# Expert-choice layer: ordering and bounds of the result scatters into the DRAM buffer and of the read-back

A Trainium2 kernel in Tile, reviewed for correctness before it was run.

## The reference

~~~python
import numpy as np
import jax
import jax.numpy as jnp
def _softmax(x, axis=-1):
    return jax.nn.softmax(x, axis=axis)
def _gelu(x):
    return jax.nn.gelu(x, approximate=True)
def _silu(x):
    return jax.nn.silu(x)
def _sigmoid(x):
    return jax.nn.sigmoid(x)
def _layernorm(x, axis=-1, eps=1e-05):
    m = jnp.mean(x, axis=axis, keepdims=True)
    v = jnp.var(x, axis=axis, keepdims=True)
    return (x - m) / jnp.sqrt(v + eps)
def _scatter_add(tgt, idx, src, axis=0):
    return tgt.at[idx].add(src)
def _segment_sum(src, seg, n):
    return jax.ops.segment_sum(src, seg, n)
kernel_name = 'mk_seq_postln_d2_jaxref_r4_4921a9'
def setup_inputs(seed: int=0):
    np.random.seed(seed)
    _w = jnp.asarray
    def _L0_attn_setup():
        import jax, jax.numpy as jnp
        import numpy as np
        B, L, D, NLAYERS, KCONV = (8, 512, 256, 3, 4)
        def _rmsnorm(x, w, eps=1e-06):
            return x * w * jax.lax.rsqrt(jnp.mean(x * x, axis=-1, keepdims=True) + eps)
        def _parallel_scan(a, b):
            a32 = a.astype(jnp.float32)
            b32 = b.astype(jnp.float32)
            log_A = jnp.cumsum(jnp.log(jnp.maximum(a32, 1e-07)), axis=1)
            log_A = jnp.maximum(log_A, -80.0)
            A = jnp.exp(log_A)
            h = A * jnp.cumsum(b32 * jnp.exp(-log_A), axis=1)
            return h.astype(a.dtype)
        def _rglru_layer(x, cw, cb, wrw, wrb, wiw, wib, la, wow, nw):
            Lx = x.shape[1]
            xp = jnp.pad(x, ((0, 0), (KCONV - 1, 0), (0, 0)))
            x_conv = cb + sum((xp[:, k:k + Lx, :] * cw[:, k] for k in range(KCONV)))
            r_t = jax.nn.sigmoid(x_conv @ wrw.T + wrb)
            i_t = jax.nn.sigmoid(x_conv @ wiw.T + wib)
            a_base = jax.nn.sigmoid(la.astype(jnp.float32)).astype(x.dtype)
            a_t = a_base ** (8.0 * r_t)
            b_t = jnp.sqrt(jnp.clip(1.0 - a_t * a_t, 1e-06, None)) * (i_t * x_conv)
            h = _parallel_scan(a_t, b_t)
            return _rmsnorm(h @ wow.T, nw)
        key = jax.random.key(seed)
        ks = jax.random.split(key, 8)
        inp = {'x': jax.random.normal(ks[0], (B, L, D), jnp.float32), 'conv_w': jax.random.normal(ks[1], (NLAYERS, D, KCONV), jnp.float32) * 0.02, 'conv_b': jnp.zeros((NLAYERS, D), jnp.float32), 'wr_w': jax.random.normal(ks[2], (NLAYERS, D, D), jnp.float32) * (1.0 / np.sqrt(D)), 'wr_b': jnp.zeros((NLAYERS, D), jnp.float32), 'wi_w': jax.random.normal(ks[3], (NLAYERS, D, D), jnp.float32) * (1.0 / np.sqrt(D)), 'wi_b': jnp.zeros((NLAYERS, D), jnp.float32), 'log_a': 3.0 + 0.1 * jax.random.normal(ks[4], (NLAYERS, D), jnp.float32), 'wo_w': jax.random.normal(ks[5], (NLAYERS, D, D), jnp.float32) * (1.0 / np.sqrt(D)), 'norm_w': jnp.ones((NLAYERS, D), jnp.float32), 'norm_out_w': jnp.ones((D,), jnp.float32)}
        return inp
    _L0_attn_in = _L0_attn_setup()
    def _L0_ffn_setup():
        import jax, jax.numpy as jnp
        import numpy as np
        key = jax.random.key(seed)
        k0, k1, k2, k3 = jax.random.split(key, 4)
        B, S, D, F, E = (8, 512, 256, 512, 8)
        x = jax.random.normal(k0, (B, S, D), dtype=jnp.float32)
        Wg = jax.random.normal(k1, (D, E), dtype=jnp.float32) * 0.02
        W1 = jax.random.normal(k2, (E, D, F), dtype=jnp.float32) * 0.02
        W2 = jax.random.normal(k3, (E, F, D), dtype=jnp.float32) * 0.02
        return {'x': x, 'Wg': Wg, 'W1': W1, 'W2': W2}
    _L0_ffn_in = _L0_ffn_setup()
    def _L1_attn_setup():
        import jax, jax.numpy as jnp
        import numpy as np
        B, S, E, H = (8, 256, 256, 16)
        EPS = 0.001
        key = jax.random.key(seed)
        ks = jax.random.split(key, 5)
        x = jax.random.normal(ks[0], (B, S, E), dtype=jnp.float32)
        Wq = jax.random.normal(ks[1], (E, E), dtype=jnp.float32) * 0.02
        Wk = jax.random.normal(ks[2], (E, E), dtype=jnp.float32) * 0.02
        Wv = jax.random.normal(ks[3], (E, E), dtype=jnp.float32) * 0.02
        rel_table = jax.random.normal(ks[4], (2 * S - 1, H), dtype=jnp.float32) * 0.02
        gamma = jnp.ones((E,), dtype=jnp.float32)
        beta = jnp.zeros((E,), dtype=jnp.float32)
        return {'x': x, 'Wq': Wq, 'Wk': Wk, 'Wv': Wv, 'rel_table': rel_table, 'gamma': gamma, 'beta': beta}
    _L1_attn_in = _L1_attn_setup()
    def _L1_ffn_setup():
        import jax, jax.numpy as jnp
        import numpy as np
        E = 16
        K = 4
        B, S, H, I = (4, 256, 256, 512)
        key = jax.random.key(seed)
        k0, k1, k2, k3 = jax.random.split(key, 4)
        scale = 0.02
        return {'hidden_states': jax.random.normal(k0, (B, S, H), jnp.float32), 'router_w': jax.random.normal(k1, (H, E), jnp.float32) * scale, 'router_b': jnp.zeros((E,), jnp.float32), 'w1': jax.random.normal(k2, (E, H, I), jnp.float32) * scale, 'b1': jnp.zeros((E, I), jnp.float32), 'w2': jax.random.normal(k3, (E, I, H), jnp.float32) * scale, 'b2': jnp.zeros((E, H), jnp.float32)}
    _L1_ffn_in = _L1_ffn_setup()
    _d = {'L0_attn_x': _L0_attn_in['x'], 'L0_attn_conv_w': _L0_attn_in['conv_w'], 'L0_attn_conv_b': _L0_attn_in['conv_b'], 'L0_attn_wr_w': _L0_attn_in['wr_w'], 'L0_attn_wr_b': _L0_attn_in['wr_b'], 'L0_attn_wi_w': _L0_attn_in['wi_w'], 'L0_attn_wi_b': _L0_attn_in['wi_b'], 'L0_attn_log_a': _L0_attn_in['log_a'], 'L0_attn_wo_w': _L0_attn_in['wo_w'], 'L0_attn_norm_w': _L0_attn_in['norm_w'], 'L0_attn_norm_out_w': _L0_attn_in['norm_out_w'], 'L0_ffn_Wg': _L0_ffn_in['Wg'], 'L0_ffn_W1': _L0_ffn_in['W1'], 'L0_ffn_W2': _L0_ffn_in['W2'], 'L1_attn_Wq': _L1_attn_in['Wq'], 'L1_attn_Wk': _L1_attn_in['Wk'], 'L1_attn_Wv': _L1_attn_in['Wv'], 'L1_attn_rel_table': _L1_attn_in['rel_table'], 'L1_attn_gamma': _L1_attn_in['gamma'], 'L1_attn_beta': _L1_attn_in['beta'], 'L1_ffn_router_w': _L1_ffn_in['router_w'], 'L1_ffn_router_b': _L1_ffn_in['router_b'], 'L1_ffn_w1': _L1_ffn_in['w1'], 'L1_ffn_b1': _L1_ffn_in['b1'], 'L1_ffn_w2': _L1_ffn_in['w2'], 'L1_ffn_b2': _L1_ffn_in['b2']}
    _x0 = _d['L0_attn_x']
    _d['L0_attn_x'] = jax.random.normal(jax.random.fold_in(jax.random.key(seed), 1), (8, 512, 256), dtype=_x0.dtype)
    del _x0
    return _d
def reference(L0_attn_x, L0_attn_conv_w, L0_attn_conv_b, L0_attn_wr_w, L0_attn_wr_b, L0_attn_wi_w, L0_attn_wi_b, L0_attn_log_a, L0_attn_wo_w, L0_attn_norm_w, L0_attn_norm_out_w, L0_ffn_Wg, L0_ffn_W1, L0_ffn_W2, L1_attn_Wq, L1_attn_Wk, L1_attn_Wv, L1_attn_rel_table, L1_attn_gamma, L1_attn_beta, L1_ffn_router_w, L1_ffn_router_b, L1_ffn_w1, L1_ffn_b1, L1_ffn_w2, L1_ffn_b2):
    def _L0_attn_ref(x, conv_w, conv_b, wr_w, wr_b, wi_w, wi_b, log_a, wo_w, norm_w, norm_out_w):
        import jax, jax.numpy as jnp
        import numpy as np
        B, L, D, NLAYERS, KCONV = (8, 512, 256, 3, 4)
        def _rmsnorm(x, w, eps=1e-06):
            return x * w * jax.lax.rsqrt(jnp.mean(x * x, axis=-1, keepdims=True) + eps)
        def _parallel_scan(a, b):
            a32 = a.astype(jnp.float32)
            b32 = b.astype(jnp.float32)
            log_A = jnp.cumsum(jnp.log(jnp.maximum(a32, 1e-07)), axis=1)
            log_A = jnp.maximum(log_A, -80.0)
            A = jnp.exp(log_A)
            h = A * jnp.cumsum(b32 * jnp.exp(-log_A), axis=1)
            return h.astype(a.dtype)
        def _rglru_layer(x, cw, cb, wrw, wrb, wiw, wib, la, wow, nw):
            Lx = x.shape[1]
            xp = jnp.pad(x, ((0, 0), (KCONV - 1, 0), (0, 0)))
            x_conv = cb + sum((xp[:, k:k + Lx, :] * cw[:, k] for k in range(KCONV)))
            r_t = jax.nn.sigmoid(x_conv @ wrw.T + wrb)
            i_t = jax.nn.sigmoid(x_conv @ wiw.T + wib)
            a_base = jax.nn.sigmoid(la.astype(jnp.float32)).astype(x.dtype)
            a_t = a_base ** (8.0 * r_t)
            b_t = jnp.sqrt(jnp.clip(1.0 - a_t * a_t, 1e-06, None)) * (i_t * x_conv)
            h = _parallel_scan(a_t, b_t)
            return _rmsnorm(h @ wow.T, nw)
        h = x
        for l in range(NLAYERS):
            h = _rglru_layer(h, conv_w[l], conv_b[l], wr_w[l], wr_b[l], wi_w[l], wi_b[l], log_a[l], wo_w[l], norm_w[l])
        return _rmsnorm(h, norm_out_w)
    def _L0_ffn_ref(x, Wg, W1, W2):
        import jax, jax.numpy as jnp
        import numpy as np
        B, S, D = x.shape
        E = Wg.shape[1]
        T = B * S
        cap = max(1, T // E)
        xt = x.reshape(T, D)
        logits = xt @ Wg
        probs = jax.nn.softmax(logits, axis=-1)
        pT = probs.T
        _, top_idx = jax.lax.top_k(pT, cap)
        sel = jnp.zeros((E, T), dtype=bool).at[jnp.arange(E)[:, None], top_idx].set(True)
        masked = jnp.where(sel, pT, -jnp.inf)
        assigned = sel.any(axis=0)
        tok2exp = jnp.where(assigned, jnp.argmax(masked, axis=0), jnp.argmax(pT, axis=0))
        weights = jnp.take_along_axis(probs, tok2exp[:, None], axis=1)[:, 0]
        out = jnp.zeros_like(xt)
        for e in range(E):
            gate = jnp.where(tok2exp == e, weights, 0.0)
            h = jax.nn.gelu(xt @ W1[e], approximate=False) @ W2[e]
            out = out + gate[:, None] * h
        return out.reshape(B, S, D)
    def _L1_attn_ref(x, Wq, Wk, Wv, rel_table, gamma, beta):
        import jax, jax.numpy as jnp
        import numpy as np
        B, S, E, H = (8, 256, 256, 16)
        EPS = 0.001
        b, s, e = x.shape
        h = rel_table.shape[1]
        scale = e ** (-0.5)
        def split_heads(t):
            return t.reshape(b, s, h, -1).transpose(0, 2, 1, 3)
        q = split_heads(x @ Wq)
        k = split_heads(x @ Wk)
        v = split_heads(x @ Wv)
        attn = jnp.einsum('bhqd,bhkd->bhqk', q, k) * scale
        attn = jax.nn.softmax(attn, axis=-1)
        r = jnp.arange(s)
        rel_index = jnp.clip(r[None, :] - r[:, None] + (s - 1), 0, 2 * s - 2)
        bias = rel_table[rel_index]
        bias = bias.reshape(-1).reshape(h, s, s)
        attn = attn + bias[None]
        out = jnp.einsum('bhqk,bhkd->bhqd', attn, v)
        out = out.transpose(0, 2, 1, 3).reshape(b, s, e)
        mu = jnp.mean(out, axis=-1, keepdims=True)
        var = jnp.var(out, axis=-1, keepdims=True)
        out = (out - mu) / jnp.sqrt(var + EPS) * gamma + beta
        return out
    def _L1_ffn_ref(hidden_states, router_w, router_b, w1, b1, w2, b2):
        import jax, jax.numpy as jnp
        import numpy as np
        E = 16
        K = 4
        B, S, H, I = (4, 256, 256, 512)
        b, s, h = hidden_states.shape
        logits = hidden_states @ router_w + router_b
        probs = jax.nn.softmax(logits, axis=-1)
        topw, topi = jax.lax.top_k(probs, K)
        topw = topw / jnp.sum(topw, axis=-1, keepdims=True)
        combine = jnp.sum(jax.nn.one_hot(topi, E, dtype=hidden_states.dtype) * topw[..., None], axis=2)
        x = hidden_states.reshape(b * s, h)
        c = combine.reshape(b * s, E)
        def body(acc, expert):
            w1e, b1e, w2e, b2e, ce = expert
            hmid = jax.nn.gelu(x @ w1e + b1e, approximate=False)
            return (acc + (hmid @ w2e + b2e) * ce[:, None], None)
        out, _ = jax.lax.scan(body, jnp.zeros_like(x), (w1, b1, w2, b2, c.T))
        return out.reshape(b, s, h)
    x = L0_attn_x
    x = _layernorm(x + _L0_attn_ref(x, L0_attn_conv_w, L0_attn_conv_b, L0_attn_wr_w, L0_attn_wr_b, L0_attn_wi_w, L0_attn_wi_b, L0_attn_log_a, L0_attn_wo_w, L0_attn_norm_w, L0_attn_norm_out_w), axis=-1)
    x = _layernorm(x + _L0_ffn_ref(x, L0_ffn_Wg, L0_ffn_W1, L0_ffn_W2), axis=-1)
    x = _layernorm(x + _L1_attn_ref(x, L1_attn_Wq, L1_attn_Wk, L1_attn_Wv, L1_attn_rel_table, L1_attn_gamma, L1_attn_beta), axis=-1)
    x = _layernorm(x + _L1_ffn_ref(x, L1_ffn_router_w, L1_ffn_router_b, L1_ffn_w1, L1_ffn_b1, L1_ffn_w2, L1_ffn_b2), axis=-1)
    return x
_drawn_inputs = setup_inputs
def setup_inputs(seed=0):
    import zlib
    import numpy as np
    out = dict(_drawn_inputs(seed))
    spreads = {'L0_attn_conv_b': (0.0, 0.1),
     'L0_attn_wr_b': (0.0, 0.1),
     'L0_attn_wi_b': (0.0, 0.1),
     'L0_attn_norm_w': (1.0, 0.2),
     'L0_attn_norm_out_w': (1.0, 0.2),
     'L1_attn_gamma': (1.0, 0.2),
     'L1_attn_beta': (0.0, 0.1),
     'L1_ffn_router_b': (0.0, 0.1),
     'L1_ffn_b1': (0.0, 0.601),
     'L1_ffn_b2': (0.0, 0.1)}
    factors = {'L0_ffn_Wg': 4.18,
     'L0_ffn_W1': 4.249,
     'L0_ffn_W2': 4.034,
     'L1_attn_Wq': 8.0,
     'L1_attn_Wk': 8.0}
    for name, (base, spread) in spreads.items():
        noise = np.random.default_rng([zlib.crc32(name.encode()), seed]).standard_normal(out[name].shape)
        drawn = base * np.exp(spread * noise) if base else spread * noise
        out[name] = jnp.asarray(drawn.astype(out[name].dtype))
    for name, factor in factors.items():
        out[name] = (out[name] * factor).astype(out[name].dtype)
    return out
~~~

## The kernel before

This version passed the check below.

Parts that the change does not touch are left out, as marked.

~~~python
import math
from contextlib import ExitStack
import numpy as np
import concourse.bass as bass
import concourse.tile as tile
from concourse import mybir
from concourse.masks import make_identity
F32 = mybir.dt.float32
I32 = mybir.dt.int32
AF = mybir.ActivationFunctionType
ALU = mybir.AluOpType
AX = mybir.AxisListType
PSUM = bass.MemoryType.PSUM
P = 128
B, S, D = 8, 512, 256
T = B * S
NC = T // P
DC = D // P
NL, KCONV = 3, 4
F = 512
FC = F // P
E0, E1, TOPK = 8, 16, 4
CAP = T // E0
H, HD, HP = 16, 16, 32
LN_EPS, RMS_EPS, ATT_EPS = 1e-5, 1e-6, 1e-3
LOG_LO, CUM_LO = math.log(1e-7), -80.0
CB, WRB, WIB, LA, NRM, NPAR = 4, 5, 6, 7, 8, 9
RW = D + E1 + 4
LT = T + P
NT0 = (T + E0 * (P - 1)) // P
NT1 = (T * TOPK + E1 * (P - 1)) // P
NW = 4
WPK = DC * F + FC * D + FC + E1
def layernorm(nc, pool, dst, src, n, eps, name):
    st = pool.tile([P, n, 6], F32, tag=f"ln_st{n}", name=f"st_{name}")
    mv = pool.tile([P, n, 2], F32, tag=f"ln_mv{n}", name=f"mv_{name}")
    rs = pool.tile([P, n], F32, tag=f"ln_rs{n}", name=f"rs_{name}")
    for c in range(n):
        nc.vector.bn_stats(st[:, c, :], src[:, c, :])
    for c in range(n):
        nc.vector.bn_aggr(mv[:, c, :], st[:, c, :])
    nc.scalar.activation(rs, mv[:, :, 1], AF.Sqrt, bias=eps)
    nc.vector.reciprocal(rs, rs)
    for c in range(n):
        nc.vector.tensor_scalar(
            dst[:, c, :], src[:, c, :], mv[:, c, 0:1], rs[:, c : c + 1],
            ALU.subtract, ALU.mult,
        )
def transpose_tokens(nc, psum, tag, ident, xT, x_tok, group):
    for dc in range(DC):
        ps = psum.tile([P, 4 * P], F32, tag=tag, name=f"tp_{group}_{dc}")
        for j in range(4):
            nc.tensor.transpose(
                ps[:, j * P : (j + 1) * P],
                x_tok[:, group * 4 + j, dc * P : (dc + 1) * P],
                ident,
            )
        dst = xT[:, dc, group * 4 * P : (group + 1) * 4 * P]
        if dc == 0:
            nc.vector.tensor_copy(dst, ps)
        else:
            nc.scalar.copy(dst, ps)
def recurrent_layers(tc, x_tok, xT, ident, eps6, eps5, a):
    nc = tc.nc
    NB = 2
    W = NB * S
    NCH = W // P
    with ExitStack() as ctx:
        wp = ctx.enter_context(tc.tile_pool(name="rw", bufs=1))
        big = ctx.enter_context(tc.tile_pool(name="rbig", bufs=2))
        sm = ctx.enter_context(tc.tile_pool(name="rsm", bufs=2))
        psA = ctx.enter_context(tc.tile_pool(name="rpsA", bufs=2, space=PSUM))
        psB = ctx.enter_context(tc.tile_pool(name="rpsB", bufs=2, space=PSUM))
        psT = ctx.enter_context(tc.tile_pool(name="rpsT", bufs=2, space=PSUM))
        par = wp.tile([P, NL, DC, NPAR], F32, name="par")
        nc.sync.dma_start(par, a["par"])
        for q in range(T // W):
            nc.sync.dma_start(
                xT[:, :, q * W : (q + 1) * W],
                a["xT"][:, q * W : (q + 1) * W].rearrange("(dc p) t -> p dc t", p=P),
            )
        w = {}
        for n in ("wr", "wi", "wo"):
            w[n] = wp.tile([P, NL, DC, D], F32, name=n)
# ... lines 85 to 88 left out
        nwb = wp.tile([P, D], F32, name="nwb")
        nc.scalar.dma_start(nwb, a["nw_last"].partition_broadcast(P))
        nob = wp.tile([P, D], F32, name="nob")
        nc.scalar.dma_start(nob, a["nw_out"].partition_broadcast(P))
        for q in range(T // W):
            nc.sync.dma_start(
                x_tok[:, q * NCH : (q + 1) * NCH, :],
                a["x"][q * W : (q + 1) * W, :].rearrange("(c p) d -> p c d", p=P),
            )
        ones = wp.tile([P, 1], F32, name="ones")
        nc.vector.memset(ones, 1.0)
        hb = wp.tile([P, NL, DC, 2], F32, name="hb")
        nc.vector.tensor_scalar_mul(hb, par[:, :, :, WRB : WIB + 1], 0.5)
        la = par[:, :, :, LA]
        sp = wp.tile([P, NL, DC], F32, name="sp")
        lin = wp.tile([P, NL, DC], F32, name="lin")
# ... lines 105 to 111 left out
        neg4 = wp.tile([P, NL, DC], F32, name="neg4")
        pos4 = wp.tile([P, NL, DC], F32, name="pos4")
        neg8 = wp.tile([P, NL, DC], F32, name="neg8")
        mlim = wp.tile([P, NL, DC], F32, name="mlim")
        clim = wp.tile([P, NL, DC], F32, name="clim")
# ... lines 117 to 122 left out
        for l in range(NL):
            for q in range(T // W):
                tg = f"{l}_{q}"
                xc = big.tile([P, DC, W], F32, tag="xc", name=f"xc_{tg}")
                for dc in range(DC):
                    src = xT[:, dc, q * W : (q + 1) * W].rearrange("p (b t) -> p b t", b=NB)
                    dst = xc[:, dc, :].rearrange("p (b t) -> p b t", b=NB)
                    nc.vector.tensor_scalar(
                        dst, src, par[:, l, dc, 3:4], par[:, l, dc, CB : CB + 1],
                        ALU.mult, ALU.add,
                    )
                    for s in range(1, KCONV):
                        nc.vector.scalar_tensor_tensor(
                            dst[:, :, s:], src[:, :, : S - s], par[:, l, dc, 3 - s : 4 - s],
                            dst[:, :, s:], ALU.mult, ALU.add,
                        )
                R = big.tile([P, DC, W], F32, tag="R", name=f"R_{tg}")
                I = big.tile([P, DC, W], F32, tag="I", name=f"I_{tg}")
                for g, (wn, dst) in enumerate((("wr", R), ("wi", I))):
                    for oc in range(DC):
                        ps = psA.tile([P, W], F32, tag="gate", name=f"gate_{tg}_{g}_{oc}")
# ... lines 144 to 155 left out
                Q = big.tile([P, DC, W], F32, tag="Q", name=f"Q_{tg}")
                C = big.tile([P, DC, W], F32, tag="C", name=f"C_{tg}")
                En = big.tile([P, DC, W], F32, tag="E", name=f"E_{tg}")
# ... lines 159 to 191 left out
                Y = big.tile([P, NCH, D], F32, tag="Y", name=f"Y_{tg}")
                ss = sm.tile([P, NCH], F32, tag="ss", name=f"ss_{tg}")
                for c in range(0, NCH, 2):
                    ps = psB.tile([P, 2, D], F32, tag="wo", name=f"wo_{tg}_{c}")
# ... lines 196 to 205 left out
                    for j in range(2):
                        junk = sm.tile([P, D], F32, tag="junk", name=f"junk_{tg}_{c}_{j}")
# ... lines 208 to 212 left out
                if l < NL - 1:
                    for c in range(NCH):
                        nc.vector.tensor_scalar_mul(Y[:, c, :], Y[:, c, :], ss[:, c : c + 1])
                    for dc in range(DC):
                        for g in range(NCH // 4):
                            ps = psT.tile([P, 512], F32, tag="tp", name=f"tp_{tg}_{dc}_{g}")
# ... lines 219 to 229 left out
                ss2 = sm.tile([P, NCH], F32, tag="ss2", name=f"ss2_{tg}")
                for c in range(NCH):
# ... lines 232 to 234 left out
                    junk = sm.tile([P, D], F32, tag="junk", name=f"junk2_{tg}_{c}")
# ... lines 236 to 240 left out
                for c in range(NCH):
                    nc.vector.scalar_tensor_tensor(
                        Y[:, c, :], Y[:, c, :], ss2[:, c : c + 1], nob, ALU.mult, ALU.mult
                    )
                xs = x_tok[:, q * NCH : (q + 1) * NCH, :]
                nc.gpsimd.tensor_add(xs, xs, Y)
                layernorm(nc, sm, xs, xs, NCH, eps5, tg)
class Lists:
    def __init__(self, tc, ctx, name, E, NT, x_ext, a):
        nc = tc.nc
        self.tc, self.nc, self.name, self.E, self.NT = tc, nc, name, E, NT
        rp = self.rp = ctx.enter_context(tc.tile_pool(name=f"{name}r", bufs=1))
        self.hp = ctx.enter_context(tc.tile_pool(name=f"{name}h", bufs=3))
        self.sm = ctx.enter_context(tc.tile_pool(name=f"{name}s", bufs=2))
        self.psX = ctx.enter_context(tc.tile_pool(name=f"{name}psX", bufs=2, space=PSUM))
        self.psH = ctx.enter_context(tc.tile_pool(name=f"{name}psH", bufs=4, space=PSUM))
        self.psO = ctx.enter_context(tc.tile_pool(name=f"{name}psO", bufs=2, space=PSUM))
        self.dram = ctx.enter_context(
            tc.tile_pool(name=f"{name}d", bufs=1, space=bass.MemoryType.DRAM)
        )
        self.rows = self.dram.tile([E * LT + P, RW], F32, name=f"{name}rows")
        self.written = []
        self.tri = rp.tile([P, P], F32, name=f"{name}tri")
        nc.sync.dma_start(self.tri, a["c_tri"])
        self.iot = rp.tile([P, E], F32, name=f"{name}iot")
        nc.sync.dma_start(self.iot, a["c_iota"][:E].partition_broadcast(P))
        self.pno = rp.tile([P, 1], F32, name=f"{name}pno")
        nc.sync.dma_start(self.pno, a["c_part"])
        self.off = rp.tile([P, E], F32, name=f"{name}off")
        nc.vector.tensor_scalar_mul(self.off, self.iot, float(LT))
        self.ones = rp.tile([P, P], F32, name=f"{name}ones")
        nc.vector.memset(self.ones, 1.0)
        nc.gpsimd.memset(x_ext[:, :, D:], 0.0)
        ids = x_ext[:, :, D + E1 : D + E1 + 1].bitcast(I32)
        nc.gpsimd.iota(ids, pattern=[[1, NC], [0, 1]], base=0, channel_multiplier=NC)
        none = self.none = rp.tile([P, RW], F32, name=f"{name}none")
        nc.gpsimd.memset(none, 0.0)
        nc.gpsimd.iota(
            none[:, D + E1 : D + E1 + 1].bitcast(I32), pattern=[[0, 1]], base=T, channel_multiplier=1
        )
        nc.sync.dma_start(self.rows[E * LT :, :], none)
    def put(self, place, row):
        tc = self.tc
        ins = self.nc.gpsimd.indirect_dma_start(
            out=self.rows[:, :], out_offset=bass.IndirectOffsetOnAxis(ap=place, axis=0),
            in_=row, in_offset=None, bounds_check=self.E * LT - 1, oob_is_err=False,
        ).ins
        tc.declare_no_dep(ins, group=self.name, reason="rows of their own")
        tc.add_to_no_dep_group(self.name, ins)
        self.written.append(ins)
    def close(self, n):
        tc, nc, rp, E, NT, nm = self.tc, self.nc, self.rp, self.E, self.NT, self.name
        NH = -(-NT // P)
        end = rp.tile([P, E], I32, name=f"{nm}end")
        nc.vector.scalar_tensor_tensor(end, n, self.pno, self.off, ALU.add, ALU.add)
        for e in range(E):
            self.put(end[:, e : e + 1], self.none)
        full = rp.tile([P, 1], F32, name=f"{nm}full")
        fence = nc.gpsimd.memset(full, 0.0).ins
        for ins in self.written:
            tc.add_manual_dep(
                fence, ins.name,
                mybir.DependencyInfo(mybir.DependencyClass.Sync, mybir.DependencyReason.DATA),
                reason="the lists are full",
            )
        tc.declare_fence(fence, group=nm)
        nb_i = rp.tile([P, E], I32, name=f"{nm}nb_i")
        nc.vector.tensor_scalar_add(nb_i, n, float(P - 1))
        nc.vector.tensor_single_scalar(nb_i, nb_i, 7, ALU.logical_shift_right)
        nb = rp.tile([P, E], F32, name=f"{nm}nb")
        nc.vector.tensor_copy(nb, nb_i)
        cum = rp.tile([P, E], F32, name=f"{nm}cum")
        nc.vector.tensor_tensor_scan(cum, self.ones[:, :E], nb, 0.0, ALU.mult, ALU.add)
        tab = self.tab = rp.tile([P, NH, 4], I32, name=f"{nm}tab")
        for h in range(NH):
            tno = rp.tile([P, 2], F32, name=f"{nm}tno{h}")
            nc.vector.tensor_scalar_add(tno[:, 0:1], self.pno, float(h * P))
            nc.vector.tensor_scalar_add(tno[:, 1:2], self.pno, float(h * P - NW))
            le = rp.tile([P, E], F32, name=f"{nm}le{h}")
            le2 = rp.tile([P, E], F32, name=f"{nm}le2{h}")
            et = rp.tile([P, 2], F32, name=f"{nm}et{h}")
            blk = rp.tile([P, 1], F32, name=f"{nm}blk{h}")
            nc.vector.tensor_scalar(
                le2, cum, tno[:, 1:2], None, ALU.is_le, ALU.add, accum_out=et[:, 1:2]
            )
            nc.vector.tensor_scalar(
                le, cum, tno[:, 0:1], None, ALU.is_le, ALU.add, accum_out=et[:, 0:1]
            )
            nc.vector.scalar_tensor_tensor(
                le2, le, 1.0, nb, ALU.mult, ALU.mult, accum_out=blk
            )
            nc.vector.tensor_sub(blk, tno[:, 0:1], blk)
            nc.vector.tensor_scalar_mul(blk, blk, float(P))
            nc.vector.scalar_tensor_tensor(blk, et[:, 0:1], float(LT), blk, ALU.mult, ALU.add)
            nc.vector.tensor_scalar_min(tab[:, h, 0:1], blk, float(E * LT))
            nc.vector.tensor_scalar(
                tab[:, h, 1:2], et[:, 0:1], float(P), float(E * P - P), ALU.mult, ALU.min
            )
            nc.vector.tensor_tensor(tab[:, h, 2:3], et[:, 0:1], et[:, 1:2], ALU.not_equal)
    def run(self, ident, w_pack, bias, done):
        nc, rp, hp, E, NT, nm = self.nc, self.rp, self.hp, self.E, self.NT, self.name
        psX, psH, psO = self.psX, self.psH, self.psO
        ws = [rp.tile([P, WPK], F32, name=f"{nm}ws{i}") for i in range(NW)]
        xgs, hTs = {}, {}
        def load(t):
            def value(n, hi):
                return nc.values_load_multi_w_load_instructions(
                    self.tab[t % P : t % P + 1, t // P, n : n + 1],
                    engines=[mybir.EngineType.SP], min_val=0, max_val=hi,
                    skip_runtime_bounds_check_because="clamped where the table is made",
                )[1][0]
            base, wrow = value(0, E * LT), value(1, E * P - P)
            xg = hp.tile([P, RW], F32, tag="xg", bufs=NW + 1, name=f"{nm}xg_{t}")
            nc.sync.dma_start(xg, self.rows[bass.ds(base, P), :])
            w = w_pack.rearrange("e p f -> (e p) f")[bass.ds(wrow, P), :]
            if t < NW:
                nc.sync.dma_start(ws[t % NW], w)
            else:
                nc.sync.dma_start(ws[t % NW], w, cond=value(2, 1))
            xgs[t] = xg
        def turn(t):
            xg = xgs[t]
            ps = psX.tile([P, DC, P], F32, tag="x", name=f"{nm}xp_{t}")
            for dc in range(DC):
                nc.tensor.transpose(ps[:, dc, :], xg[:, dc * P : (dc + 1) * P], ident)
            xq = hp.tile([P, DC, P], F32, tag="xq", name=f"{nm}xq_{t}")
            nc.vector.tensor_copy(xq, ps)
            xgs[t] = (xg, xq)
        def first(t):
            xg, xq = xgs[t]
            w = ws[t % NW]
            hT = hp.tile([P, FC, P], F32, tag="hT", name=f"{nm}hT_{t}")
            for fc in range(FC):
                ps = psH.tile([P, P], F32, tag="h", name=f"{nm}h_{t}_{fc}")
# ... lines 375 to 386 left out
        def second(t):
# ... lines 388 to 390 left out
            ps = psO.tile([P, D], F32, tag="o", name=f"{nm}o_{t}")
# ... lines 392 to 409 left out
def expert_choice_gates(nc, rp, psR, ident, x_tok_T, a, M, W):
    NS = NC // 2
    wg = rp.tile([P, DC, E0], F32, name="wg")
    nc.sync.dma_start(wg, a["Wg"].rearrange("(dc p) e -> p dc e", p=P))
    blk = rp.tile([P, P], F32, name="blk")
    nc.sync.dma_start(blk, a["c_blk"])
    low = rp.tile([P, P], F32, name="low")
    nc.sync.dma_start(low, a["c_low"])
    lg = psR.tile([P, NC, E0], F32, tag="x", name="lg0")
    for c in range(NC):
# ... lines 420 to 424 left out
    ex = rp.tile([P, NC, E0], F32, name="ex0")
    st = rp.tile([P, NC], F32, name="st0")
# ... lines 427 to 431 left out
    pr = rp.tile([P, 2, E0, NS], F32, name="pr0")
# ... lines 433 to 438 left out
    pt_ps = psR.tile([P, 2 * P], F32, tag="x", name="pt_ps")
# ... lines 440 to 443 left out
    pt = rp.tile([P, 2 * P], F32, name="pt")
    nc.vector.tensor_copy(pt, pt_ps)
    thr = rp.tile([P, 1], I32, name="thr")
    nc.vector.memset(thr, 0)
    for bit in range(29, -1, -1):
        cand = rp.tile([P, 1], I32, tag="cand", bufs=2, name=f"cand{bit}")
        nc.vector.tensor_single_scalar(cand, thr, 1 << bit, ALU.bitwise_or)
        hit = rp.tile([P, 2 * P], F32, tag="hit", bufs=2, name=f"hit{bit}")
        cnt = rp.tile([P, 1], F32, tag="cnt", bufs=2, name=f"cnt{bit}")
        nc.vector.tensor_scalar(
            hit, pt, cand.bitcast(F32), None, ALU.is_ge, ALU.add, accum_out=cnt
        )
        tot = psR.tile([P, 1], F32, tag="x", name=f"tot{bit}")
        nc.tensor.matmul(tot, blk, cnt, start=True, stop=True)
        ge = rp.tile([P, 1], I32, tag="ge", bufs=2, name=f"ge{bit}")
# ... lines 459 to 463 left out
    sel = rp.tile([P, 2 * P], F32, name="sel")
    eq = rp.tile([P, 2 * P], F32, name="eq")
    rank = rp.tile([P, 2 * P], F32, name="rank")
    ngt = rp.tile([P, 1], F32, name="ngt")
    left = rp.tile([P, 1], F32, name="left")
    one = rp.tile([P, 1], F32, name="one")
    nc.vector.memset(one, 1.0)
    nc.vector.tensor_scalar(sel, pt, thr_f, None, ALU.is_gt, ALU.add, accum_out=ngt)
    nc.vector.tensor_scalar(eq, pt, thr_f, None, ALU.is_equal)
    nc.vector.tensor_tensor_scan(
        rank, one.to_broadcast([P, 2 * P]), eq, 0.0, ALU.mult, ALU.add
    )
    before = psR.tile([P, 1], F32, tag="x", name="before")
    nc.tensor.matmul(before, blk, ngt, start=True, stop=False)
    nc.tensor.matmul(before, low, rank[:, 2 * P - 1 : 2 * P], start=False, stop=True)
    nc.vector.tensor_scalar(left, before, -1.0, float(CAP), ALU.mult, ALU.add)
    nc.vector.scalar_tensor_tensor(eq, rank, left, eq, ALU.is_le, ALU.mult)
    nc.vector.tensor_add(sel, sel, eq)
    sl_ps = psR.tile([P, 2 * P], F32, tag="x", name="sl_ps")
# ... lines 483 to 486 left out
    sl = rp.tile([P, 2, E0, NS], F32, name="sl")
    nc.vector.tensor_copy(sl.rearrange("p j e s -> p (j e s)"), sl_ps)
    desc = rp.tile([P, E0, NS], F32, name="desc")
    for e in range(E0):
        nc.vector.memset(desc[:, e, :], float(E0 - e))
    for jh in range(2):
        Sj, Pj = sl[:, jh], pr[:, jh]
        def across(op, src, dst):
            nc.vector.tensor_reduce(dst, src.rearrange("p e s -> p s e"), AX.X, op)
        def spread(v):
            return v.unsqueeze(1).to_broadcast([P, E0, NS])
        top = rp.tile([P, NS], F32, tag="top", bufs=2, name=f"top{jh}")
# ... lines 499 to 507 left out
            M.rearrange("p (s j) e -> p j e s", j=2)[:, jh], Sj, spread(top), ALU.is_equal
        )
def expert_choice_layer(tc, x_ext, xT, ident, a):
    nc = tc.nc
    x_tok = x_ext[:, :, :D]
    with ExitStack() as ctx:
        L = Lists(tc, ctx, "m0", E0, NT0, x_ext, a)
        rp = L.rp
        res = L.dram.tile([T + P, D], F32, name="res0")
        for g in range(NC // 4):
            transpose_tokens(nc, L.psH, "h", ident, xT, x_tok, g)
        M = rp.tile([P, NC, E0], F32, name="M0")
        expert_choice_gates(
            nc, rp, L.psX, ident, xT, a, M, x_ext[:, :, D].rearrange("p (s j) -> p j s", j=2)
        )
        rk = L.psX.tile([P, NC, E0], F32, tag="x", name="rk0")
        nc.tensor.matmul(rk, L.tri, M, start=True, stop=True)
        tot = L.psX.tile([P, NC, E0], F32, tag="x", name="tot0")
        nc.tensor.matmul(tot, L.ones, M, start=True, stop=True)
        keep = rp.tile([P, E0, NC], F32, name="keep0")
        nc.vector.memset(keep, 1.0)
        nc.vector.memset(keep[:, :, 0:1], 0.0)
        cnt = rp.tile([P, E0, NC], F32, name="cnt0")
        nc.vector.tensor_copy(cnt, tot.rearrange("p c e -> p e c"))
        upto = rp.tile([P, E0, NC], F32, name="upto0")
        nc.vector.tensor_tensor_scan(
            upto.rearrange("p e c -> p (e c)"), keep.rearrange("p e c -> p (e c)"),
            cnt.rearrange("p e c -> p (e c)"), 0.0, ALU.mult, ALU.add,
        )
        n = rp.tile([P, E0], F32, name="n0")
        nc.vector.tensor_copy(n, upto[:, :, NC - 1])
        nc.vector.tensor_sub(cnt, upto, cnt)
        nc.vector.tensor_add(cnt, cnt, L.off.unsqueeze(2).to_broadcast([P, E0, NC]))
        pl = rp.tile([P, NC, E0], F32, name="pl0")
        nc.vector.tensor_add(pl, rk, cnt.rearrange("p e c -> p c e"))
        nc.vector.tensor_mul(pl, pl, M)
        slot = rp.tile([P, NC], I32, name="slot0")
        fs = rp.tile([P, NC], F32, name="fs0")
        nc.vector.reduce_sum(fs, pl, AX.X)
        nc.vector.tensor_copy(slot, fs)
        for c in range(NC):
            L.put(slot[:, c : c + 1], x_ext[:, c, :])
        L.close(n)
        moved = []
        def done(t, row, ps, w):
            z = L.hp.tile([P, D], F32, tag="z", bufs=4, name=f"z_{t}")
            nc.vector.scalar_tensor_tensor(
                z, ps, row[:, D : D + 1], row[:, :D], ALU.mult, ALU.add
            )
            ins = nc.gpsimd.indirect_dma_start(
                out=res[:, :],
                out_offset=bass.IndirectOffsetOnAxis(
                    ap=row[:, D + E1 : D + E1 + 1].bitcast(I32), axis=0
                ),
                in_=z, in_offset=None, bounds_check=T + P - 1, oob_is_err=False,
            )
        L.run(ident, a["w0_pack"], False, done)
        src = res[:T, :].rearrange("(p c) d -> p c d", p=P)
        for g in range(NC // 4):
            nc.sync.dma_start(x_tok[:, g * 4 : (g + 1) * 4, :], src[:, g * 4 : (g + 1) * 4, :])
def attention_layer(tc, x_tok, xT, ident, eps5, eps3, a):
    nc = tc.nc
    NQ = S // P
    VW = HD + 1
    with ExitStack() as ctx:
        wp = ctx.enter_context(tc.tile_pool(name="aw", bufs=1))
        qk = ctx.enter_context(tc.tile_pool(name="aqk", bufs=2))
        pp = ctx.enter_context(tc.tile_pool(name="ap", bufs=10))
        sm = ctx.enter_context(tc.tile_pool(name="as", bufs=2))
        wq = wp.tile([P, DC, H * HP], F32, name="wq")
        nc.sync.dma_start(wq, a["Wq"].rearrange("(dc p) o -> p dc o", p=P))
        wk = wp.tile([P, DC, H * HP], F32, name="wk")
        nc.sync.dma_start(wk, a["Wk"].rearrange("(dc p) o -> p dc o", p=P))
        wv = wp.tile([P, DC, D], F32, name="wv")
        nc.sync.dma_start(wv, a["Wv"].rearrange("(dc p) o -> p dc o", p=P))
        bt = wp.tile([P, 8, P], F32, name="bt")
        nc.sync.dma_start(bt, a["bt"].rearrange("p (i y) -> p i y", i=8))
        gam = wp.tile([P, D], F32, name="gam")
        nc.sync.dma_start(gam, a["gamma"].partition_broadcast(P))
        bet = wp.tile([P, D], F32, name="bet")
        nc.sync.dma_start(bet, a["beta"].partition_broadcast(P))
        krow = wp.tile([P, 1], F32, name="krow")
        nc.sync.dma_start(krow, a["c_krow"])
        V = wp.tile([P, NC, H, VW], F32, name="V")
        AO = wp.tile([P, NC, D], F32, name="AO")
        nc.gpsimd.memset(V[:, :, :, HD : HD + 1], 1.0)
        with ExitStack() as pre:
            psT = pre.enter_context(tc.tile_pool(name="apsT", bufs=3, space=PSUM))
            psV = pre.enter_context(tc.tile_pool(name="apsV", bufs=3, space=PSUM))
            for g in range(NC // 4):
                xs = x_tok[:, g * 4 : (g + 1) * 4, :]
                layernorm(nc, sm, xs, xs, 4, eps5, f"m0_{g}")
                transpose_tokens(nc, psT, "t", ident, xT, x_tok, g)
                for c in range(4 * g, 4 * g + 4, 2):
                    ps = psV.tile([P, 2, D], F32, tag="o", name=f"v_{c}")
                    for j in range(2):
                        for dc in range(DC):
                            nc.tensor.matmul(
                                ps[:, j, :], xT[:, dc, (c + j) * P : (c + j + 1) * P], wv[:, dc, :],
                                start=(dc == 0), stop=(dc == DC - 1),
                            )
                    nc.vector.tensor_copy(
                        V[:, c : c + 2, :, :HD], ps.rearrange("p c (h d) -> p c h d", h=H)
                    )
            for h in range(H):
                bh = sm.tile([P, 7, 8, HD], F32, tag="bh", name=f"bh_{h}")
                y0 = 4 * (15 - h)
                for wdw in range(7):
                    nc.gpsimd.tensor_copy(bh[:, wdw], bt[:, :, y0 + wdw : y0 + wdw + 61 : 4])
                bhf = bh.rearrange("p w i j -> p w (i j)")
                ps = psV.tile([P, NQ, B, HD], F32, tag="o", name=f"bv_{h}")
                for qc in range(NQ):
                    for kc in range(NQ):
                        nc.tensor.matmul(
# ... lines 622 to 632 left out
        psA = ctx.enter_context(tc.tile_pool(name="apsA", bufs=3, space=PSUM))
        psB = ctx.enter_context(tc.tile_pool(name="apsB", bufs=3, space=PSUM))
        psO = ctx.enter_context(tc.tile_pool(name="apsO", bufs=1, space=PSUM))
        psM = ctx.enter_context(tc.tile_pool(name="apsM", bufs=1, space=PSUM))
        po = psO.tile([P, S], F32, name="po")
        nc.vector.memset(po, 0.0)
        nmx = [wp.tile([P, NQ, 4, HP], F32, name=f"nmx{i}") for i in range(2)]
# ... lines 640 to 643 left out
        def proj(u, n):
            b, g = units[u]
            wt = (wq, wk)[n]
            ps = psM.tile([P, S], F32, tag="m", name=f"qk_{u}_{n}")
# ... lines 648 to 652 left out
            if n == 0:
                qTs[u] = qk.tile([P, S], F32, tag="qT", name=f"qT_{u}")
                nc.scalar.mul(qTs[u], ps, D ** -0.5)
            else:
                kTs[u] = qk.tile([P, S], F32, tag="kT", bufs=3, name=f"kT_{u}")
                nc.scalar.activation(kTs[u], ps, AF.Identity, bias=krow)
        def scores(u, i):
            qc, pair = i // 2, i % 2
            for h4 in (2 * pair, 2 * pair + 1):
                r = slice(h4 * HP, (h4 + 1) * HP)
                ps = psA.tile([P, S], F32, tag="s", name=f"s_{u}_{i}_{h4}")
# ... lines 664 to 669 left out
        def maxima(u):
            ps = psM.tile([P, S], F32, tag="m", name=f"mx_{u}")
# ... lines 672 to 676 left out
            qAs[u] = qk.tile([P, S], F32, tag="qA", name=f"qA_{u}")
            nc.vector.tensor_add(qAs[u], qTs[u], ps)
        def expo(u, i):
            kc, pair = i // 2, 1 - i % 2
            for h4 in (2 * pair, 2 * pair + 1):
                r = slice(h4 * HP, (h4 + 1) * HP)
                ps = psB.tile([P, S], F32, tag="t", name=f"t_{u}_{i}_{h4}")
# ... lines 684 to 686 left out
                pes[u, kc, h4] = pp.tile([P, S], F32, tag="pe", name=f"pe_{u}_{kc}_{h4}")
# ... lines 688 to 695 left out
        def finish(u):
            b, g = units[u]
            oT = qk.tile([P, S], F32, tag="oT", name=f"oT_{u}")
            nc.scalar.copy(oT, po)
            ps = psM.tile([P, NQ, 4, HP], F32, tag="m", name=f"ot_{u}")
# ... lines 701 to 704 left out
            den = sm.tile([P, NQ * 4], F32, tag="den", name=f"den_{u}")
            psf = ps.rearrange("p q h r -> p (q h) r")
            nc.vector.reciprocal(den, psf[:, :, HD])
            on = sm.tile([P, NQ, 4, HD], F32, tag="on", name=f"on_{u}")
# ... lines 709 to 714 left out
        U = len(units)
# ... lines 716 to 734 left out
        for g in range(NC // 8):
            ao = AO[:, g * 8 : (g + 1) * 8, :]
            xs = x_tok[:, g * 8 : (g + 1) * 8, :]
            layernorm(nc, sm, ao, ao, 8, eps3, f"ao_{g}")
            nc.vector.tensor_mul(ao, ao, gam.unsqueeze(1).to_broadcast([P, 8, D]))
# ... lines 740 to 742 left out
def token_choice_layer(tc, x_ext, xT, ident, eps5, a, out):
    nc = tc.nc
    G = 8
    x_tok = x_ext[:, :, :D]
    with ExitStack() as ctx:
        L = Lists(tc, ctx, "m1", E1, NT1, x_ext, a)
        rp, hp, sm, psX, psH, psO, iot = L.rp, L.hp, L.sm, L.psX, L.psH, L.psO, L.iot
        gp = ctx.enter_context(tc.tile_pool(name="m1g", bufs=2))
        acc = [L.dram.tile([T + P, D], F32, name=f"acc{i}") for i in range(2)]
        wr = rp.tile([P, DC, E1], F32, name="wr1")
        nc.sync.dma_start(wr, a["router_w"].rearrange("(dc p) e -> p dc e", p=P))
        rb = rp.tile([P, E1], F32, name="rb1")
        nc.sync.dma_start(rb, a["router_b"].partition_broadcast(P))
        b2 = rp.tile([E1, D], F32, name="b2")
        nc.sync.dma_start(b2, a["b2"])
        zero = rp.tile([P, D], F32, name="zero1")
        nc.vector.memset(zero, 0.0)
        sums = [x[:T, :].rearrange("(p c) d -> p c d", p=P) for x in acc]
        nc.sync.dma_start(sums[1], zero.unsqueeze(1).to_broadcast([P, NC, D]))
        for x in acc:
            nc.sync.dma_start(x[T : T + P, :], zero)
        run = rp.tile([P, G + 1, E1], F32, name="run")
        nc.vector.memset(run[:, 0, :], 0.0)
        for g in range(NC // G):
            cs = slice(g * G, (g + 1) * G)
            for h in range(G // 4):
                transpose_tokens(nc, psH, "h", ident, xT, x_tok, g * G // 4 + h)
            lg = psX.tile([P, G, E1], F32, tag="x", name=f"lg1_{g}")
            for j in range(G):
# ... lines 772 to 777 left out
            pr = gp.tile([P, G, E1], F32, tag="pr", name=f"pr1_{g}")
            st = gp.tile([P, G], F32, tag="st", name=f"st1_{g}")
# ... lines 780 to 788 left out
            m8 = gp.tile([P, G, 8], F32, tag="m8", name=f"m8_{g}")
            i8 = gp.tile([P, G, 8], mybir.dt.uint32, tag="i8", name=f"i8_{g}")
# ... lines 791 to 793 left out
            fi = gp.tile([P, G, TOPK], F32, tag="fi", name=f"fi_{g}")
            nc.vector.tensor_copy(fi, i8[:, :, :TOPK])
            hot = gp.tile([P, G * TOPK, E1], F32, tag="hot", name=f"hot_{g}")
# ... lines 797 to 801 left out
            M = gp.tile([P, G, E1], F32, tag="M", name=f"M_{g}")
# ... lines 803 to 805 left out
            C = x_ext[:, cs, D : D + E1]
# ... lines 807 to 812 left out
            rk = psX.tile([P, G, E1], F32, tag="x", name=f"rk_{g}")
            nc.tensor.matmul(rk, L.tri, M, start=True, stop=False)
            nc.tensor.matmul(rk, L.ones, run[:, :G, :], start=False, stop=True)
            nc.vector.tensor_add(pr, rk, L.off.unsqueeze(1).to_broadcast([P, G, E1]))
            nc.vector.tensor_copy(run[:, 0, :], run[:, G, :])
# ... lines 818 to 823 left out
            slot = rp.tile([P, G, TOPK], I32, name=f"slot_{g}")
# ... lines 825 to 828 left out
            for h in range(G // 4):
                ps = psX.tile([E1, 4 * P], F32, tag="x", name=f"ct_ps{g}_{h}")
                for j in range(4):
                    nc.tensor.transpose(ps[:, j * P : (j + 1) * P], C[:, 4 * h + j, :], ident)
                ct = gp.tile([E1, 4 * P], F32, tag="ct", name=f"ct_{g}_{h}")
                nc.vector.tensor_copy(ct, ps)
                xb = gp.tile([P, 4, D], F32, tag="xb", name=f"xb_{g}_{h}")
                for c2 in range(2):
                    po = psO.tile([P, 2, D], F32, tag="o", name=f"b2_{g}_{h}_{c2}")
# ... lines 838 to 840 left out
                    c = g * G + 4 * h + 2 * c2
                    nc.vector.tensor_add(xb[:, 2 * c2 : 2 * c2 + 2, :], x_tok[:, c : c + 2, :], po)
                c = g * G + 4 * h
                nc.sync.dma_start(sums[0][:, c : c + 4, :], xb)
        nps = psX.tile([P, E1], F32, tag="x", name="n_ps")
        nc.tensor.matmul(nps, L.ones, run[:, 0, :], start=True, stop=True)
        n = rp.tile([P, E1], F32, name="n1")
        nc.vector.tensor_copy(n, nps)
        L.close(n)
        def done(t, row, ps, w):
            gt = sm.tile([P, 1], F32, tag="gt", bufs=4, name=f"gt_{t}")
            junk = sm.tile([P, E1], F32, tag="junk", name=f"junk_{t}")
# ... lines 853 to 855 left out
            y = hp.tile([P, D], F32, tag="y", bufs=4, name=f"y_{t}")
            nc.vector.tensor_scalar_mul(y, ps, gt)
            nc.gpsimd.indirect_dma_start(
# ... lines 859 to 861 left out
                ),
                in_=y, in_offset=None, compute_op=ALU.add,
            )
        L.run(ident, a["w_pack"], True, done)
        for g in range(NC // 4):
            ys = []
            for i in range(2):
                yt = hp.tile([P, 4, D], F32, tag=f"f{i}", name=f"f{i}_{g}")
                nc.sync.dma_start(yt, sums[i][:, g * 4 : (g + 1) * 4, :])
                ys.append(yt)
            nc.gpsimd.tensor_add(ys[0], ys[0], ys[1])
            layernorm(nc, sm, ys[0], ys[0], 4, eps5, f"m1_{g}")
            nc.sync.dma_start(
                out[g * 4 * P : (g + 1) * 4 * P, :].rearrange("(c p) d -> p c d", p=P), ys[0]
            )
def block(tc, a, out, stages=4):
    nc = tc.nc
    with tc.tile_pool(name="const", bufs=1) as cp:
        ident = cp.tile([P, P], F32, name="ident")
        make_identity(nc, ident)
        eps = {}
        for n, v in (("eps5", LN_EPS), ("eps6", RMS_EPS), ("eps3", ATT_EPS)):
            eps[n] = cp.tile([P, 1], F32, name=n)
            nc.vector.memset(eps[n], v)
        x_ext = cp.tile([P, NC, RW], F32, name="x_ext")
        x_tok = x_ext[:, :, :D]
        xT = cp.tile([P, DC, T], F32, name="xT")
        recurrent_layers(tc, x_tok, xT, ident, eps["eps6"], eps["eps5"], a)
        if stages > 1:
            expert_choice_layer(tc, x_ext, xT, ident, a)
        if stages > 2:
            attention_layer(tc, x_tok, xT, ident, eps["eps5"], eps["eps3"], a)
        if stages > 3:
            token_choice_layer(tc, x_ext, xT, ident, eps["eps5"], a, out)
        else:
            nc.sync.dma_start(out.rearrange("(c p) d -> p c d", p=P), x_tok)
def pack(w1, w2, b1):
    e = w1.shape[0]
    hot = np.repeat(np.eye(e, E1, dtype=w1.dtype)[:, None, :], P, axis=1)
    return np.ascontiguousarray(np.concatenate([
        w1.reshape(e, DC, P, F).transpose(0, 2, 1, 3).reshape(e, P, DC * F),
# ... lines 903 to 905 left out
def layouts(i):
# ... lines 907 to 925 left out
    tab = i["L1_attn_rel_table"]
    row = 8 * np.arange(P)[None, None, :] + 7 + np.arange(8)[:, None, None] - np.arange(8)[None, :, None]
    m["bt"] = con(tab[np.minimum(row, tab.shape[0] - 1)].transpose(0, 3, 1, 2).reshape(P, 8 * P))
    m["router_w"], m["router_b"] = i["L1_ffn_router_w"], i["L1_ffn_router_b"]
# ... lines 930 to 932 left out
    p = np.arange(P)
    same = (p[:, None] // 16) == (p[None, :] // 16)
    m["c_tri"] = (p[:, None] < p[None, :]).astype(np.float32)
    m["c_iota"] = np.arange(E1, dtype=np.float32)
    m["c_part"] = p.astype(np.float32).reshape(P, 1)
    m["c_krow"] = (p % HP == HD).astype(np.float32).reshape(P, 1)
    m["c_blk"] = same.astype(np.float32)
    m["c_low"] = (same & (p[:, None] < p[None, :])).astype(np.float32)
    return m
def kernel(**inputs):
    import concourse.bacc as bacc
    from concourse.bass_utils import run_bass_kernel_spmd
    nc = bacc.Bacc("TRN2", target_bir_lowering=False, num_devices=1)
    arrays, aps = {}, {}
    for name, v in layouts(inputs).items():
        arrays[f"in_{name}"] = np.ascontiguousarray(v)
        aps[name] = nc.dram_tensor(
            f"in_{name}", v.shape, mybir.dt.from_np(v.dtype), kind="ExternalInput"
        ).ap()
    out = nc.dram_tensor("out", (T, D), F32, kind="ExternalOutput").ap()
# ... lines 953 to 957 left out
~~~

## The change

The expert-choice layer writes each finished 128-row tile to its token rows in the DRAM buffer `res` with an indirect DMA, and these scatters used to run strictly one after another. Each token belongs to one expert, so the rows of different tiles are disjoint and two scatters may be under way at once. Padding rows, whose ids start at `T`, are dropped by a tighter bounds check, so they no longer share the spare rows at the end of `res`. The read-back into `x_tok` waits for the last two scatters, and a shared `SYNC` constant replaces an inline expression.

~~~diff
--- before.py
+++ after.py
@@ -24,8 +24,9 @@
 H, HD, HP = 16, 16, 32
 LN_EPS, RMS_EPS, ATT_EPS = 1e-5, 1e-6, 1e-3
 LOG_LO, CUM_LO = math.log(1e-7), -80.0
 CB, WRB, WIB, LA, NRM, NPAR = 4, 5, 6, 7, 8, 9
+SYNC = mybir.DependencyInfo(mybir.DependencyClass.Sync, mybir.DependencyReason.DATA)
 RW = D + E1 + 4
 LT = T + P
 NT0 = (T + E0 * (P - 1)) // P
 NT1 = (T * TOPK + E1 * (P - 1)) // P
@@ -297,13 +298,9 @@
             self.put(end[:, e : e + 1], self.none)
         full = rp.tile([P, 1], F32, name=f"{nm}full")
         fence = nc.gpsimd.memset(full, 0.0).ins
         for ins in self.written:
-            tc.add_manual_dep(
-                fence, ins.name,
-                mybir.DependencyInfo(mybir.DependencyClass.Sync, mybir.DependencyReason.DATA),
-                reason="the lists are full",
-            )
+            tc.add_manual_dep(fence, ins.name, SYNC, reason="the lists are full")
         tc.declare_fence(fence, group=nm)
         nb_i = rp.tile([P, E], I32, name=f"{nm}nb_i")
         nc.vector.tensor_scalar_add(nb_i, n, float(P - 1))
         nc.vector.tensor_single_scalar(nb_i, nb_i, 7, ALU.logical_shift_right)
@@ -558,14 +555,23 @@
                 out=res[:, :],
                 out_offset=bass.IndirectOffsetOnAxis(
                     ap=row[:, D + E1 : D + E1 + 1].bitcast(I32), axis=0
                 ),
-                in_=z, in_offset=None, bounds_check=T + P - 1, oob_is_err=False,
-            )
+                in_=z, in_offset=None, bounds_check=T - 1, oob_is_err=False,
+            ).ins
+            if len(moved) > 0:
+                tc.declare_no_dep(ins, moved[-1], reason="rows of their own")
+            if len(moved) > 1:
+                tc.add_manual_dep(ins, moved[-2].name, SYNC, reason="two under way")
+            moved.append(ins)
         L.run(ident, a["w0_pack"], False, done)
         src = res[:T, :].rearrange("(p c) d -> p c d", p=P)
         for g in range(NC // 4):
-            nc.sync.dma_start(x_tok[:, g * 4 : (g + 1) * 4, :], src[:, g * 4 : (g + 1) * 4, :])
+            ins = nc.sync.dma_start(
+                x_tok[:, g * 4 : (g + 1) * 4, :], src[:, g * 4 : (g + 1) * 4, :]
+            ).ins
+            for last in moved[-2:]:
+                tc.add_manual_dep(ins, last.name, SYNC, reason="all rows are there")
 def attention_layer(tc, x_tok, xT, ident, eps5, eps3, a):
     nc = tc.nc
     NQ = S // P
     VW = HD + 1
~~~

## The check

The check is the build for the chip, then a run in the instruction-level simulator with its race detector on. The run must end, and the outputs must be finite and agree with the reference within bounds. The ways it can end:

A. it passes
B. a data race: two accesses to the same memory (SBUF, PSUM or DRAM) that nothing orders, a PSUM bank conflict among them
C. a semaphore race: a wait that different increments can meet, or an increment or clear that is not ordered with a wait and can change what the wait sees
D. deadlock or hang: instructions wait on each other for ever, whether the build finds the cycle, the simulator stops, or the run times out
E. NaN or inf turns up in an output or on the way
F. wrong values: finite, but they differ from the reference by more than the check allows
G. a read of memory that was never written or still holds another tile's data, or an access out of bounds
H. the build refuses the kernel: no space, an operand or instruction that the hardware rules do not allow, or a check of the builder such as low-precision accumulation
I. the chip stops the program with an error

## The review, before the run

**Order among the scatters (greatest risk).** Every scatter names `out=res[:, :]`, so by default each depends on the one before. `tc.declare_no_dep(ins, moved[-1], ...)` removes that edge, and `tc.add_manual_dep(ins, moved[-2].name, SYNC, ...)` puts back the edge to the one before that.
- Scatter 0 has no predecessor on `res`, and scatter 1 may overlap scatter 0.
- Scatter 2 waits for 0, scatter 3 for 1, and so on up to 38 (`NT0` = (4096 + 1016) // 128 = 39).
- This forms an even and an odd chain, with at most one scatter of each in flight.
- The Trainium skill's page "DMA: Bandwidth & Descriptors" says a shared queue does not order two DMAs. Neighbouring scatters are therefore truly concurrent, and safety rests on disjoint rows.

**Are the rows disjoint?** Real ids are token numbers.
- `M` marks one expert per token, since descending weights break ties, and `slot` places each token once. No id below 4096 occurs in two tiles.
- Padding rows come from `none`, with ids `T + p`. They fill the tail of each expert's last block and every tile clamped to `E * LT`.
- Under the old bound `T + P - 1`, two neighbouring tiles with padding would both write `res[T + p]`. With `bounds_check=T - 1, oob_is_err=False`, ids 4096..4223 exceed 4095 and are skipped. This closes the one real overlap.
- A tile made only of padding moves nothing, which is legal.

**Read-back.** Each of the eight reads of `src` gets edges to `moved[-2:]`, that is 38 and 37. Scatter 38 was issued after a wait for 36, which followed 34, down to 0. Scatter 37 covers the odd chain the same way, so all 39 have landed. An automatic edge to the last writer only duplicates one of these. The reads touch `res[:T]` only. All 4096 rows are written, and the never-written rows from `T` up are never read.

**Semaphore counts.** The same page warns that two DMAs in flight on one semaphore can satisfy each other's waits. The software DMA lanes number eight, and in the run loop only the scatters use GpSimd DMA; loads go through `nc.sync`. With lanes taken in turn, k, k-1 and k-2 sit on different semaphores. The next user of k-2's lane is k+6, which is behind k's wait in GpSimd order. The list-filling puts already run many at once and are all collected by the fence before the first list load.

**Buffers in flight.** `z` has 4 slots and is released by its scatter, so `z_t` waits for scatter t-4. `row` is `xg` with `NW + 1` = 5 slots, and the scatter reads its id column, so a later load waits for that scatter. The removed edge joins two scatters that share no SBUF tile, so no slot protection is lost.

**Reordering and deadlock.** If the scheduler swapped two neighbours, the chains would still hold and the read-back still names both ends. Every new edge points backwards in code order, and scatter t-4 needs nothing from tile t. There is no cycle.

**Other points found safe.**
- `SYNC` is the same value as the old inline expression, and `close` is otherwise unchanged.
- `.ins` is taken from the scatters as `put` already does. `add_manual_dep` gets consumer and producer name in the order the passing fence uses.
- Arithmetic, shapes and dtypes are untouched. `x_tok` is overwritten under the same tracked dependencies as before.

**Least trusted place.** The pairwise form of `declare_no_dep` together with out-of-bounds dropping deserves the least trust. `put` shows concurrent scatters passing, but through a group and with no index out of range. If the race detector counted skipped rows, or the whole of `res`, neighbours would be flagged. The `put` precedent argues against the whole-tensor reading, and skipped rows write no bytes.

Chances: A 0.78, B 0.09, C 0.04, D 0.02, E 0.01, F 0.02, G 0.01, H 0.02, I 0.01.

Forecast: A

## The result

The version passed the check. It also gave the right result on a Trainium2 chip.

## An earlier try

An earlier version of this change failed with a data race:

~~~text
RaceCondition: Single-core race (core 0)
WRITE(res0_1946) without proper synchronization with prior op WRITE(res0_1946) that updates DMASW3_49 to 160, but this WRITE only waited on DMASW3_49 >= 144. Both are SDMA packets (numbered per (queue, engine) ring, over the whole run, in the order their producers registered them): prior is packet #75 on SWDGE queue 0 (qPoolDynamic) engine 4; current is packet #76 on SWDGE queue 0 (qPoolDynamic) engine 0: different SDMA engines of one queue, and nothing but a waited semaphore orders packets across engines. Remedy: wait the earlier DMA's semaphore before issuing the later one, or keep every pac [cut]
Prior Instruction I-4288 :  PL DMACopy wait:S[DVE_49]>=830 out=[dt.float32@res0_1946_set:[[256, 4224], [1, 256]]] in=[dt.float32@z_35_4284_set:[[256, 128], [1, 256]], dt.int32@m0xg_35_4119_set+272:[[276, 128], [1, 1]], R[Pool_val_4223_4286]] queue=qPoolDynamic mode=Copy oob_is_err=False cce_op=AluOpType.bypass single_packet=False ant_dge_precooked=False  update:S[DMASW3_49]+=16
[cut]
~~~

From that version to this one:

~~~diff
--- before.py
+++ after.py
@@ -550,19 +550,19 @@
             z = L.hp.tile([P, D], F32, tag="z", bufs=4, name=f"z_{t}")
             nc.vector.scalar_tensor_tensor(
                 z, ps, row[:, D : D + 1], row[:, :D], ALU.mult, ALU.add
             )
             ins = nc.gpsimd.indirect_dma_start(
                 out=res[:, :],
                 out_offset=bass.IndirectOffsetOnAxis(
                     ap=row[:, D + E1 : D + E1 + 1].bitcast(I32), axis=0
                 ),
-                in_=z, in_offset=None, bounds_check=T + P - 1, oob_is_err=False,
+                in_=z, in_offset=None, bounds_check=T - 1, oob_is_err=False,
             ).ins
             if len(moved) > 0:
                 tc.declare_no_dep(ins, moved[-1], reason="rows of their own")
             if len(moved) > 1:
                 tc.add_manual_dep(ins, moved[-2].name, SYNC, reason="two under way")
             moved.append(ins)
         L.run(ident, a["w0_pack"], False, done)
         src = res[:T, :].rearrange("(p c) d -> p c d", p=P)
         for g in range(NC // 4):
~~~

## Which parts matter

Each of these was run through the same check:

- the change without its part at lines 301 to 305 (from `tc.add_manual_dep(`) of the kernel before: passed the check
- the change without its part at lines 567 to 567 (from `nc.sync.dma_start(x_tok[:, g * 4 : (g + 1) * 4, :], src[:, g * 4 : (g `) of the kernel before: passed the check

## Why

**Neighbouring scatters: the deciding place.** `tc.declare_no_dep(ins, moved[-1], ...)` removes the order between scatter k and scatter k-1. Nothing waits between these two, so they must write different rows of `res`.

Real token ids meet that need. `M` gives each token one expert, and `slot` places the token once, so no id below 4096 is in two tiles.

Padding ids do not meet it. `none` carries `T + p`, and `end` is `n + pno + off`, so an expert's padding starts with id 4096 right after its last real row. A tile clamped to `E * LT` holds ids 4096 to 4223. Any two tiles that hold padding therefore share row 4096.

With `bounds_check=T - 1, oob_is_err=False` those ids exceed 4095 and are skipped. With `T + P - 1` they are written.

**The earlier try decides this.** The diff from it to this version changes only that bound, and it failed with `WRITE(res0_1946) without proper synchronization`. The printed destination pattern covers all 4224 rows, yet the verdict changed with the bound. So the detector accepted unordered neighbouring scatters once the skipped rows were no longer written.

The message names the earlier scatter, and its numbers let the later one be inferred. The layer issues 32 puts for tokens and 8 for list ends, so scatter k is GpSimd DMA number 40 + k, counted from 0. Scatter 35 is number 75, which matches `packet #75` and `z_35`. Number 76 is then scatter 36. With eight lanes in turn, 75 falls on lane 3 as that lane's tenth use, and 10 × 16 = 160, as printed. This assumes that no left-out line issues another GpSimd DMA before them and that each DMA adds one packet to each ring, since packets are numbered per ring.

Scatter 36 was made to wait for 34 by `moved[-2]`, and for nothing that covers 35. Whether tile 35 is the tail of an expert's list or a clamped tile is not shown. A clamped tile is all padding, and a tail holds padding unless the expert's count is a multiple of 128.

**Dropping the padding costs no value.** The read-back takes `res[:T, :]` only, and all 4096 of those rows are written, each by its token's tile. Rows from `T` up are neither written nor read.

**Read-back.** Tracing the new edges, scatter 38 stands on 36, 34 and so on, and 37 stands on the odd scatters. `for last in moved[-2:]` therefore covers all 39. The run without this part also passed, so these edges are not needed for the check. Something else orders scatter 37 before the reads, and the runs do not show whether that is Tile's own tracking of both writers or some other wait.

**Semaphores and slots.** With lanes in turn, scatters k, k-1 and k-2 increment different semaphores, so none can satisfy a wait meant for another. `z` has four slots and `xg` has `NW + 1` = 5. Each scatter reads both, so a slot is not refilled before its scatter is done.

**The `SYNC` constant** is a rewrite. The run without the part in `close` passed as well.

**Not settled.** Leaving out the `moved[-2]` edge was not run. With disjoint rows the writes themselves may not need it, but the read-back argument above rests on it. Removing `declare_no_dep` alone was not run either.

## On a chip

The version also gave the right result on a Trainium2 chip, but that result does not show how often neighbouring scatters really overlapped there. The overlap rests on rows that never coincide; each row is 256 fp32 values, 1024 bytes, above the 512 bytes under which the Trainium skill's page "DMA: Bandwidth & Descriptors" says a DMA engine does a read-modify-write.

## The review in hindsight

The review was right. The deciding step was to check the padding ids as well as the token ids: "Under the old bound `T + P - 1`, two neighbouring tiles with padding would both write `res[T + p]`." It found that `T - 1` closes this. The earlier try failed on scatter 35 and, by the packet numbers, its neighbour 36.

Its least trusted place was also well chosen. It asked whether the detector would count skipped rows or the whole of `res`, and the pair of runs answers that it does not. Its assumption of lanes "taken in turn" fits the semaphore values in the tool message.

One point was left open. "An automatic edge to the last writer only duplicates one of these" does not say whether anything but the new loop orders scatter 37 before the reads, and the version without the loop passes.

## What to carry to other kernels

When an order between indirect writes to one buffer is removed, list every index that can reach the bounds check, padding and clamped tiles included, and check that no index that passes it occurs in two writes that may overlap. In this kernel the spare rows shared as a dumping place passed while the writes ran one by one and raced once two could be in flight; dropping them with the bound cured it here. Placing both DMAs on one queue is no substitute: the Trainium skill's page "DMA: Bandwidth & Descriptors" leaves only the completion semaphore as an order between them.
